# A change to a kernel

A Trainium2 kernel in raw Bass. Each change is traced through the code before it is run; then its result is given, and at the end why.

## The inputs

From the reference program:

~~~python
kernel_name = 'mk_prb_d2_jaxref_r8_741ee9'
~~~

The reference program's inputs, by name, type and shape:

~~~text
L0_attn_x: float32 [4, 1024, 128]
L0_attn_wq: float32 [128, 128]
L0_attn_bq: float32 [128]
L0_attn_wk: float32 [128, 128]
L0_attn_bk: float32 [128]
L0_attn_wv: float32 [128, 128]
L0_attn_bv: float32 [128]
L0_attn_wo: float32 [128, 128]
L0_attn_bo: float32 [128]
L0_ffn_router_w: float32 [7, 128]
L0_ffn_routing_bias: float32 [7]
L0_ffn_sw1: float32 [352, 128]
L0_ffn_sw2: float32 [128, 352]
L0_ffn_sw3: float32 [352, 128]
L0_ffn_ew1: float32 [7, 352, 128]
L0_ffn_ew2: float32 [7, 128, 352]
L0_ffn_ew3: float32 [7, 352, 128]
L1_attn_w_in: float32 [384, 128]
L1_attn_b_in: float32 [384]
L1_attn_w_out: float32 [128, 128]
L1_attn_b_out: float32 [128]
L1_ffn_theta: float32 [128, 128]
L1_ffn_phi: float32 [128, 128]
L1_ffn_theta_noise: float32 [128, 128]
L1_ffn_phi_noise: float32 [128, 128]
~~~

## The kernel

This version passes the check below. Parts that the changes do not touch are left out, as marked.

~~~python
from contextlib import ExitStack
import concourse.bass as bass
import numpy as np
from concourse import mybir
F32 = mybir.dt.float32
BF16 = mybir.dt.bfloat16
I32 = mybir.dt.int32
U32 = mybir.dt.uint32
ALU = mybir.AluOpType
ACT = mybir.ActivationFunctionType
AX = mybir.AxisListType.X
P = 128
B, N, D = 4, 1024, 128
H = 16
HD = D // H
NT = N // P
HEADS = B * H
GROUP = 4
GROUPS = HEADS // GROUP
PER_BATCH = H // GROUP
E, I = 7, 352
NE = E + 1
# ... lines 23 to 33 left out
JOBS = 7
SHARED = B * NT
PAIRS_OF_JOBS = (JOBS + 1) // 2
FIRST_JOBS, LAST_JOBS = 3, 12
TILES = JOBS * (LAST_JOBS - FIRST_JOBS + 1)
# ... lines 39 to 41 left out
ROUTED_JOBS = FIRST_JOBS + SHARED // JOBS
# ... lines 43 to 49 left out
AUX = 3
# ... lines 51 to 63 left out
class Chain:
    def __init__(self, eng, sem, base=0):
        self.eng, self.sem, self.count = eng, sem, base
    def step(self, instruction):
        instruction.then_inc(self.sem, 1)
        self.count += 1
    def wait(self):
        self.eng.wait_ge(self.sem, self.count)
class Order:
    def __init__(self, full, free, tiles):
        self.full, self.free, self.tiles = full, free, tiles
        self.made, self.turn, self.slot, self.of = 0, [0] * len(free), 0, {}
    def again(self):
        new = Order(self.full, self.free, self.tiles)
        new.made, new.turn, new.slot, new.of = self.made, list(self.turn), self.slot, dict(self.of)
        return new
    def begin(self, pe, key, slot=None):
        if slot is None:
            slot, self.slot = self.slot, (self.slot + 1) % RING
        if self.turn[slot]:
            pe.wait_ge(self.free[slot], self.turn[slot])
# ... lines 85 to 90 stand in the diff
        return self.tiles[slot]
    def release(self, key):
        return self.free[self.of[key][1]]
    def emptied(self, eng, key):
        _, slot, turn = self.of[key]
        eng.wait_ge(self.free[slot], turn + 1)
    def all_free(self, eng):
        for slot, turn in enumerate(self.turn):
            if turn:
                eng.wait_ge(self.free[slot], turn)
def build(nc, d):
    with ExitStack() as ctx, ExitStack() as scores_ctx, ExitStack() as room:
        left = lambda n, s, t=F32: ctx.enter_context(nc.sbuf_tensor(n, s, t))
        right = lambda n, s, t=F32: room.enter_context(nc.sbuf_tensor(n, s, t, side="right"))
        sem = lambda n: nc.alloc_semaphore(name=n)
        def packed(pack, alloc):
            out = {}
            for kind, widths in PACKS[pack].items():
                tile, at_col = alloc(f"{pack}_{kind}", [P, sum(widths.values())]), 0
                out[kind] = tile
                for n, width in widths.items():
                    out[n] = tile[:, at_col:at_col + width]
                    at_col += width
# ... lines 114 to 154 left out
        w13, w2 = right("w13", [P, NE, 2, I]), right("w2", [P, NE, 3, D])
        xj, xjt, yj = right("xj", [P, JOBS, D]), right("xjt", [P, JOBS * P]), right("yj", [P, JOBS, D])
        gate = right("gate", [P, JOBS, I])
        ht = right("ht", [P, JOBS, 3 * P])
        h1 = ht[:, :, 0:I]
# ... lines 160 to 173 left out
        psum = lambda c, n, s: c.enter_context(nc.psum_tensor(n, s, F32))
        ring = [psum(ctx, f"ring{i}", [P, N]) for i in range(RING)]
        with ExitStack() as own:
            pvb = [psum(own, f"pvb{i}", [P, 512]) for i in range(2)]
        with ExitStack() as own:
            aux = psum(own, "aux", [P, N])
        angles_in, early_in, fixed_in, limit_in, rows_in, cs_stored = (
            sem(n) for n in ("angles_in", "early_in", "fixed_in", "limit_in", "rows_in", "cs_stored"))
        reduced, trig_done, filled_const, ones_made, ones_stored, places_clear, zeroed, scaled = (
            sem(n) for n in ("reduced", "trig_done", "filled_const", "ones_made", "ones_stored", "places_clear",
                             "zeroed", "scaled"))
        dve_steps, held, flag_ready = sem("dve_steps"), sem("held"), sem("flag_ready")
        pool_steps = sem("pool_steps")
        ring_full = sem("ring_full")
        ring_free = [sem(f"ring_free{i}") for i in range(RING + 1)]
        x_in, x_half = [sem(f"x_in{i}") for i in range(2)], sem("x_half")
        xg_stored = [sem(f"xg_stored{i}") for i in range(2)]
        var_ready, std_ready, xn_ready = (sem(n) for n in ("var_ready", "std_ready", "xn_ready"))
        sq_ready, q_split, k_split, sump_ready = (
            sem(n) for n in ("sq_ready", "q_split", "k_split", "sump_ready"))
        root_first, q_ready, k_ready, sk_ready, qr_ready, q_half, first_stored, ang_steps = (
            sem(n) for n in ("root_first", "q_ready", "k_ready", "sk_ready", "qr_ready", "q_half", "first_stored",
                             "ang_steps"))
        q_stored, k_stored, sum_stored, v_stored = (
            sem(n) for n in ("q_stored", "k_stored", "sum_stored", "v_stored"))
        stk_in = [sem(f"stk_in{i}") for i in range(2)]
        val_in = [sem(f"val_in{i}") for i in range(GROUP)]
        root_done, exp_done, pv_done, ot_ready, turned, rden_ready, att_ready, att_out = (
            sem(n) for n in ("root_done", "exp_done", "pv_done", "ot_ready", "turned", "rden_ready", "att_ready",
# ... lines 203 to 211 stand in the diff
        q_split1, k_split1, q_stored1, k_stored1, v1_out, mixed, mag_half = (
            sem("b_" + n) for n in ("q_split", "k_split", "q_stored", "k_stored", "v", "mixed", "mag_half"))
        zeroed1, exp1_done, summed, inv_done, w_done, weighed = (
            sem("a1_" + n) for n in ("zeroed", "exp", "summed", "inv", "w", "weighed"))
        stk1_in = [sem(f"stk1_in{i}") for i in range(GROUP)]
        mag_root, mag_added, f_added, out_done = (sem("f_" + n) for n in ("mag_root", "mag_added", "added", "out"))
        g_in, g_s, g_copied, g_root, g_max, g_exp, g_turn, g_pt, g_pv, g_rd, g_att, g_out, g_slot = (
            sem("g_" + n) for n in ("in", "s", "copied", "root", "max", "exp", "turn", "pt", "pv", "rd", "att",
                                    "out", "slot"))
        g1_in, g1_s, g1_max, g1_neg, g1_exp, g1_free = (
            sem("g1_" + n) for n in ("in", "s", "max", "neg", "exp", "free"))
        Q, K = 0, 1
        first_order = Order(ring_full, ring_free, [*(r[:] for r in ring), aux[:]])
        rows_of = lambda name, lo, n: d[name][lo:lo + n, :].rearrange("(t p) c -> p t c", p=P)
        def load_tokens(sp, o, b):
            if b >= 2:
                sp.wait_ge(xg_stored[b % 2], 16 * (b // 2))
                o.emptied(sp, ("turn0", b - 2))
            sp.dma_start(x0[b % 2][:, :, :], rows_of("x", b * N, N)).then_inc(x_in[b % 2], 16)
        def load_first_tokens(sp):
            for i, done in enumerate((x_in[0], x_half)):
# ... lines 233 to 236 left out
        def store_stack(sp, layer, side, parts, b, done, lo=0, hi=P):
            dst = d[f"stack{layer}"][b * D + lo:b * D + hi]
            for part in range(3):
                n, r = 3 - part, PAIRS.index((0, part))
                src = bcast(parts[lo:hi, part, :], 1, n) if side == Q else parts[lo:hi, 0:n, :]
                sp.dma_start(dst[:, r:r + n, side, :], src).then_inc(done, 16)
# ... lines 243 to 246 left out
        def store_prepared(sp, o, b):
# ... lines 248 to 250 left out
            o.emptied(sp, ("v0", b))
# ... lines 252 to 263 left out
        def pe_turn0(pe, o, b):
            tile = o.begin(pe, ("turn0", b))
# ... lines 266 to 268 left out
            mm.then_inc(ring_full, 1)
        def pe_project0(pe, o, b, name):
            tile = o.begin(pe, (name + "0", b))
            o.emptied(pe, ("turn0", b))
            for cols in HALVES:
                mm = nc.tensor.matmul(tile[:, cols], early["w" + name + "0"], xt0[:, cols], start=True, stop=True)
            mm.then_inc(ring_full, 1)
        def pe_value0(pe, o, b):
            tile = o.begin(pe, ("v0", b))
# ... lines 278 to 280 left out
            mm.then_inc(ring_full, 1)
        def pe_route0(pe, o, b):
            tile = o.begin(pe, ("route0", b))
# ... lines 284 to 286 left out
            mm.then_inc(ring_full, 1)
        def pe_sums0(pe, o, b):
            tile = o.begin(pe, ("sums0", b))
            if b:
                pe.wait_ge(sq_ready, b)
            else:
                o.emptied(pe, ("q0", 0))
# ... lines 294 to 297 left out
            mm.then_inc(ring_full, 1)
# ... lines 299 to 323 left out
        def dve_keep_turned0(dve, o, b):
            tile = o.filled(dve, ("turn0", b))
            nc.vector.tensor_copy(xt0[:], tile).then_inc(o.release(("turn0", b)), 1)
        def dve_keep_q0(dve, o, b):
            tile = o.filled(dve, ("q0", b))
            dve.wait_ge(q_split, b)
            nc.vector.tensor_scalar(qf0[:], tile, -2.0, bq0s, ALU.mult, ALU.add).then_inc(o.release(("q0", b)), 1)
        def dve_keep_k0(dve, o, b):
            tile = o.filled(dve, ("k0", b))
            dve.wait_ge(k_split, b)
            nc.vector.tensor_scalar(kf0[:], tile, early["bk0"], None, ALU.add).then_inc(o.release(("k0", b)), 1)
        def dve_keep_v0(dve, o, b):
            tile = o.filled(dve, ("v0", b))
# ... lines 337 to 340 left out
            va.then_inc(o.release(("v0", b)), 1)
        def dve_keep_route0(dve, o, b):
            tile = o.filled(dve, ("route0", b))
            nc.vector.tensor_tensor(LG[:, b * NT:(b + 1) * NT, :], tile[:, 0:64].rearrange("p (t e) -> p t e", e=8)[:, :, 0:E],
                                    bcast(fixed["rb"], 1, NT), ALU.add).then_inc(o.release(("route0", b)), 1)
        def dve_keep_sums0(dve, o, b):
            tile = o.filled(dve, ("sums0", b))
            dve.wait_ge(sump_ready, b)
            nc.vector.tensor_copy(sums[:], tile[0:64, :]).then_inc(o.release(("sums0", b)), 1)
# ... lines 350 to 365 left out
        def pool_qk0(pool, o, chain, b):
            o.emptied(pool, ("sums0", b - 1))
            o.emptied(pool, ("q0", b))
            nc.gpsimd.tensor_tensor(sq[:], qf0[:], qf0[:], ALU.mult)
            o.emptied(pool, ("k0", b))
# ... lines 371 to 375 left out
        def pool_sums0(pool, o, chain, b):
            o.emptied(pool, ("sums0", b))
            pool.wait_ge(sum_stored, 32 * b)
            pool_split0(pool, chain, sums[:], sump, sump_ready)
        def act_first(act, o):
            act.wait_ge(var_ready, 1)
            nc.scalar.activation(rstd[:], mv[:, :, 1], ACT.Sqrt).then_inc(root_first, 1)
            tile = o.filled(act, ("turn0", 0))
            for cols in HALVES:
                cp = nc.scalar.activation(xt0[:, cols], tile[:, cols], ACT.Copy)
            cp.then_inc(o.release(("turn0", 0)), 1)
            act.wait_ge(scaled, 1)
            tile = o.filled(act, ("q0", 0))
            nc.scalar.activation(qf0[:], tile, ACT.Identity, bias=bq0s, scale=-2.0)
            nc.scalar.activation(qp0[:, 0, :], tile, ACT.Identity, bias=bq0s, scale=-2.0).then_inc(q_ready, 1)
            nc.scalar.activation(sq[:], tile, ACT.Square, bias=bq0s, scale=-2.0).then_inc(o.release(("q0", 0)), 1)
# ... lines 392 to 395 left out
            tile = o.filled(act, ("sums0", 0))
            nc.scalar.activation(sump[:, 0, :], tile[0:64, :], ACT.Copy)
            nc.scalar.activation(sums[:], tile[0:64, :], ACT.Copy).then_inc(o.release(("sums0", 0)), 1)
# ... lines 399 to 403 left out
        def dve_first(dve, o, chain):
            tile = o.filled(dve, ("k0", 0))
            nc.vector.tensor_scalar(kf0[:], tile, early["bk0"], None, ALU.add).then_inc(k_ready, 1)
            nc.vector.tensor_scalar(kp0[:, 0, :], tile, early["bk0"], None, ALU.add).then_inc(o.release(("k0", 0)), 1)
            o.emptied(dve, ("k0", 0))
# ... lines 409 to 414 left out
            o.emptied(dve, ("sums0", 0))
# ... lines 416 to 420 left out
        def load_stack0(sp, n, slot, done):
            for side in SIDES:
                load_half_stack0(sp, n, side, slot, done)
        def load_half_stack0(eng, n, side, slot, done):
            eng.dma_start(stk0[slot][side.start:side.start + SUM_ROW],
                          d["stack0"][n * HD:(n + 1) * HD].rearrange("e r s t -> (e r) s t")).then_inc(done, 16)
            eng.dma_start(stk0[slot][side.start + SUM_ROW:side.start + ROWS], d["sums0"][n]).then_inc(done, 16)
        def load_values(sp, n, place):
            sp.dma_start(val[place][:], d["v0"][n].rearrange("p (j w) -> p j w", w=VW)).then_inc(val_in[place], 16)
        def pe_scores0(pe, o, group, place, j):
            slot = place % 2
            if j == 0:
                pe.wait_ge(stk_in[slot], 64 * (2 * group + place // 2 + 1))
            tile = o.begin(pe, ("qk", group, place, j))
            for side, cols in zip(SIDES, HALVES):
# ... lines 436 to 448 stand in the diff
            for c in range(4):
                mm = nc.tensor.matmul(pvb[place % 2][32 * c:32 * c + VW, 0:256], val[place][:, j, :],
                                      S[place][:, j * N + c * 256:j * N + (c + 1) * 256],
                                      start=(j == 0), stop=(j == CH - 1))
            mm.then_inc(pv_done, 1)
        def pe_turn_out0(pe, group, place):
            pe.wait_ge(ot_ready, GROUP * group + place + 1)
            for t in range(2):
                mm = nc.tensor.transpose(pvb[place % 2][:, 256 + t * P:256 + (t + 1) * P],
                                         ot[:, t * P:(t + 1) * P], ident)
            mm.then_inc(turned, 1)
        def dve_keep_distances(dve, o, group, place, j):
            tile = o.filled(dve, ("qk", group, place, j))
            if group:
                dve.wait_ge(pv_done, CHG * (group - 1) + place * CH + j + 1)
# ... lines 464 to 466 left out
            nc.vector.tensor_scalar(S[place][:, j * N:(j + 1) * N], tile, 1e-12, None,
                                    ALU.max).then_inc(o.release(("qk", group, place, j)), 1)
        def dve_take_out(dve, group, place):
            dve.wait_ge(pv_done, CHG * group + (place + 1) * CH)
            nc.vector.tensor_copy(ot[:], pvb[place % 2][:, 0:256]).then_inc(ot_ready, 1)
        def dve_divide(dve, group, place):
            dve.wait_ge(turned, GROUP * group + place + 1)
            if place == 0:
                dve.wait_ge(att_out, 32 * group) if group else dve.wait_ge(places_clear, 16 * len(CLEARS))
            t = pvb[place % 2][:, 256:512].rearrange("p (k w) -> p k w", w=32)
            nc.vector.reciprocal(rden[:, place, :], t[:, :, HD]).then_inc(rden_ready, 1)
            dve.wait_ge(rden_ready, GROUP * group + place + 1)
            nc.vector.tensor_tensor(attg[:, :, place * HD:(place + 1) * HD], t[:, :, 0:HD],
                                    bcast(rden[:, place, :], 2, HD), ALU.mult).then_inc(att_ready, 1)
        def pool_store_out(pool, group):
            pool.wait_ge(att_ready, GROUP * (group + 1))
            for t in range(2):
                dst = d["att0"][group].rearrange("(c t p) w -> t p c w", c=4, t=2)[t]
                pool.dma_start(dst, attg[:, 4 * t:4 * t + 4, :]).then_inc(att_out, 16)
        def act_root(act, o, group, place):
            o.emptied(act, ("qk", group, place, CH - 1))
            nc.scalar.activation(S[place][:], S[place][:], ACT.Sqrt).then_inc(root_done, 1)
        def act_first_root(act, o, place):
            for j in range(1, CH, 2):
                o.emptied(act, ("qk", 0, place, j))
# ... lines 492 to 494 left out
        def act_exp0(act, group, place):
            act.wait_ge(root_done, GROUP * group + place + 1)
# ... lines 497 to 504 left out
        r_room = w2[:, 1:NE, :, :].rearrange("p e k c -> p (e k c)")
        r_end = [0]
        def part(rows, *shape):
            begin, r_end[0] = r_end[0], r_end[0] + int(np.prod(shape))
            assert r_end[0] <= (NE - 1) * 3 * D
            piece = r_room[0:rows, begin:r_end[0]]
# ... lines 511 to 517 left out
        tokens = w13[:, :, :, :].rearrange("p e a i -> p (e a i)")[:, 2 * I:2 * I + SHARED * D]
# ... lines 519 to 524 left out
        def pe_rank(pe, o):
            tile = o.begin(pe, ("rank", 0))
# ... lines 527 to 530 left out
            nc.tensor.matmul(tile[:, 512:512 + TOK * E], all_ones, one_hot, start=True, stop=True).then_inc(ring_full, 1)
        def dve_clip(dve, o):
            o.emptied(dve, ("route0", B - 1))
# ... lines 534 to 573 left out
        def dve_keep_ranks(dve, o):
            tile = o.filled(dve, ("rank", 0))
# ... lines 576 to 578 left out
            nc.vector.tensor_copy(run[0], counts).then_inc(o.release(("rank", 0)), 1)
        def dve_place(dve, o, chain):
            o.emptied(dve, ("rank", 0))
# ... lines 582 to 634 left out
        def load_own_tokens(sp):
            sp.dma_start(tokens.rearrange("p (t c) -> p t c", c=D), rows_of("xg", 0, B * N)).then_inc(tok_in, 16)
        def pool_place_tokens(pool):
# ... lines 638 to 640 left out
            for t in range(TOK):
                pool.indirect_dma_start(
                    out=d["xg"][:, :], out_offset=bass.IndirectOffsetOnAxis(ap=pos[:, t:t + 1], axis=0),
                    in_=tokens[:, t * D:(t + 1) * D], in_offset=None).then_inc(placed, 16)
        def load_shared_weights(sp):
            sp.dma_start(w13[:, 0:1, :, :], d["w13"][0:1].rearrange("e c a i -> c e a i")).then_inc(w_in, 16)
            sp.dma_start(w2[:, 0:1, :, :], d["w2"][0:1].rearrange("e p k c -> p e k c")).then_inc(w_in, 16)
        def load_other_weights(sp):
            sp.wait_ge(placed, 16 * TOK)
            sp.dma_start(w13[:, 1:NE, :, :], d["w13"][1:NE].rearrange("e c a i -> c e a i")).then_inc(w_rest, 16)
            sp.dma_start(w2[:, 1:NE, :, :], d["w2"][1:NE].rearrange("e p k c -> p e k c")).then_inc(w_rest, 16)
        def load_jobs(sp, o, v):
            if v > FIRST_JOBS:
                o.emptied(sp, ("tokens", v - 1))
            if v >= ROUTED_JOBS:
                sp.wait_ge(placed, 16 * TOK)
            first = (v - FIRST_JOBS) * JOBS
            sp.dma_start(xj[:, :, :], d["xg"][first * P:(first + JOBS) * P, :].rearrange("(j p) c -> p j c", p=P)
                         ).then_inc(xj_in, 16)
        def expert_of(pe, v, j):
            tile = (v - FIRST_JOBS) * JOBS + j
            if tile < SHARED:
                return 0
            return pe.value_load(expert[0:1, tile:tile + 1], min_val=0, max_val=E)
        def weights_of(tile, e, *rest):
            return tile[:, bass.ds(e, 1)] if not isinstance(e, int) else tile[:, e:e + 1]
        def pe_tokens(pe, o, v):
            tile = o.begin(pe, ("tokens", v))
            pe.wait_ge(xj_in, 16 * (v - FIRST_JOBS + 1))
# ... lines 670 to 688 stand in the diff
            for j in range(2 * i, min(2 * i + 2, JOBS)):
                for c in range(3):
# ... lines 691 to 706 stand in the diff
        def dve_keep_up(dve, o, v):
            for j in range(JOBS):
                tile = o.filled(dve, ("up", v, j))
                nc.vector.tensor_copy(h1[:, j, :], tile[:, 0:I]).then_inc(h1_done, 1)
                dve.wait_ge(h1_done, JOBS * (v - FIRST_JOBS) + j + 1)
                nc.vector.tensor_tensor(gate[:, j, :], h1[:, j, :], tile[:, 512:512 + I],
                                        ALU.mult).then_inc(o.release(("up", v, j)), 1)
        def act_tanh(act, o, v):
            o.emptied(act, ("up", v, JOBS - 1))
            nc.scalar.activation(h1, h1, ACT.Tanh, scale=0.5).then_inc(tanh_done, 1)
        def pool_hidden(pool, v):
            n = v - FIRST_JOBS + 1
            pool.wait_ge(tanh_done, n)
            nc.gpsimd.tensor_tensor(h1, h1, gate[:, :, :], ALU.mult).then_inc(part_done, 1)
            pool.wait_ge(part_done, n)
            nc.gpsimd.tensor_tensor(gate[:, :, :], gate[:, :, :], h1, ALU.add).then_inc(hid_done, 1)
        def dve_keep_hidden(dve, o, v, i):
            tile = o.filled(dve, ("hidden", v, i))
            pair = slice(2 * i, min(2 * i + 2, JOBS))
# ... lines 726 to 735 stand in the diff
            pool.dma_start(d["yg"][first * P:(first + JOBS) * P, :].rearrange("(j p) c -> p j c", p=P),
                           yj[:, :, :]).then_inc(y_stored, 16)
        Y_ALL = 16 * (LAST_JOBS - FIRST_JOBS + 1)
        def load_late(sp):
            sp.dma_start(late["full"][:], d["late_full"]).then_inc(late_in, 16)
            sp.dma_start(late["rows"][:], d["late_rows"].to_broadcast([P, 3 * D])).then_inc(late_in, 16)
            sp.dma_start(cs[:], d["cs"]).then_inc(late_in, 16)
        def load_residual(sp, b):
            sp.dma_start(X[b][:, :, :], rows_of("x", b * N, N)).then_inc(X_in, 16)
        def load_attention(sp, b):
# ... lines 746 to 765 left out
        def pe_turn_att(pe, o, b, slot):
            tile = o.begin(pe, ("aturn", b), slot)
# ... lines 768 to 772 left out
            mm.then_inc(ring_full, 1)
            yield
        def dve_keep_att(dve, o, b):
            tile = o.filled(dve, ("aturn", b))
            nc.vector.tensor_copy(att_t[:], tile).then_inc(o.release(("aturn", b)), 1)
        def pe_project_att(pe, o, b, slot):
            tile = o.begin(pe, ("awo", b), slot)
            pe.wait_ge(late_in, 48)
            o.emptied(pe, ("aturn", b))
# ... lines 782 to 786 left out
            mm.then_inc(ring_full, 1)
            yield
        def dve_add_att(dve, o, b):
            tile = o.filled(dve, ("awo", b))
            dve.wait_ge(based, b + 1)
            nc.vector.tensor_tensor(X[b][:, :, :], X[b][:, :, :], tile.rearrange("p (t c) -> p t c", c=D), ALU.add
                                    ).then_inc(o.release(("awo", b)), 1)
        def dve_add_shared(dve, o, b, t):
            if t == 0:
                dve.wait_ge(ysh_in, 16 * (b + 1))
                o.emptied(dve, ("awo", b))
# ... lines 798 to 815 left out
        def dve_normalise1(dve, o, b, t):
            if t == 0:
                dve.wait_ge(std1, b + 1)
                o.emptied(dve, ("aturn", b))
# ... lines 820 to 824 left out
        def pe_turn1(pe, o, b, slot):
            tile = o.begin(pe, ("turn1", b), slot)
# ... lines 827 to 831 left out
            mm.then_inc(ring_full, 1)
            yield
        def dve_keep_turned1(dve, o, b):
            tile = o.filled(dve, ("turn1", b))
            nc.vector.tensor_copy(xt1[:], tile).then_inc(o.release(("turn1", b)), 1)
        def pe_project1(pe, o, b, name, slot):
            tile = o.begin(pe, (name + "1", b), slot)
            o.emptied(pe, ("turn1", b))
# ... lines 840 to 843 left out
            mm.then_inc(ring_full, 1)
            yield
        def dve_keep_q1(dve, o, b):
            tile = o.filled(dve, ("q1", b))
            nc.vector.tensor_scalar(qf1, tile, late["bq1"], None, ALU.add).then_inc(o.release(("q1", b)), 1)
        def pool_split_q1(pool, o, chain, b):
            o.emptied(pool, ("q1", b))
            pool.wait_ge(q_stored1, 48 * b)
            pool_split0(pool, chain, qf1, qp1, q_split1)
        def dve_keep_k1(dve, o, b):
            tile = o.filled(dve, ("k1", b))
            nc.vector.tensor_scalar(kf1, tile, late["bk1"], None, ALU.add).then_inc(o.release(("k1", b)), 1)
        def dve_split_k1(dve, o, chain, b, i):
            if i == 0:
                o.emptied(dve, ("k1", b))
# ... lines 859 to 868 left out
        def pe_value1(pe, o, b, slot):
            tile = o.begin(pe, ("v1", b), slot)
# ... lines 871 to 875 left out
            mm.then_inc(ring_full, 1)
            yield
        def dve_keep_v1(dve, o, b):
            tile = o.filled(dve, ("v1", b))
            nc.vector.tensor_tensor(V1[b][:, :, :], tile.rearrange("p (t c) -> p t c", c=D),
                                    bcast(late["bv1"], 1, NT), ALU.add).then_inc(o.release(("v1", b)), 1)
        def pe_mix(pe, o, b, i, slot):
# ... lines 883 to 888 left out
            mm.then_inc(ring_full, 1)
            yield
        def dve_square_mix(dve, o, b, i):
# ... lines 892 to 894 left out
            nc.vector.tensor_copy(ri, parts).then_inc(o.release(("mix", b, i)), 1)
# ... lines 896 to 918 left out
        def pe_scores1(pe, o, n, i):
# ... lines 920 to 922 left out
            scores1(tile, n % GROUP, i).then_inc(ring_full, 1)
        def act_exp1(act, o, n, i):
# ... lines 925 to 928 left out
            elif i == 0:
                act.wait_ge(pv_done, CHG * (GROUPS - 1) + CH)
            if sum_by_act(n, i):
                if n >= 2 * GROUP:
                    act.wait_ge(w_done, n // GROUP - 1)
                nc.scalar.activation(EX[i // 2][:, i % 2, :], tile, ACT.Exp, scale=SCALE1,
                                     accum_out=den[n // GROUP % 2][:, n % GROUP, i:i + 1]
                                     ).then_inc(o.release(("qk1", n, i)), 1)
            else:
                nc.scalar.activation(EX[i // 2][:, i % 2, :], tile, ACT.Exp, scale=SCALE1
                                     ).then_inc(o.release(("qk1", n, i)), 1)
# ... lines 940 to 947 left out
        def dve_weigh(dve, u, sums_ready, count):
            side, b = u % 2, u // PER_BATCH
            dve.wait_ge(sums_ready, count)
            nc.vector.reciprocal(wsum[side][:], den[side][:]).then_inc(inv_done, 1)
            dve.wait_ge(inv_done, u + 1)
            nc.vector.tensor_tensor(wsum[side][:], wsum[side][:], den[side][:], ALU.mult).then_inc(w_done, 1)
# ... lines 954 to 959 left out
        def pe_turn_end(pe, o, b, slot):
# ... lines 961 to 966 left out
            mm.then_inc(ring_full, 1)
            yield
        def dve_keep_end(dve, o, b):
            tile = o.filled(dve, ("fturn", b))
            nc.vector.tensor_copy(fatt[:], tile).then_inc(o.release(("fturn", b)), 1)
        def pe_project_end(pe, o, b, slot):
# ... lines 973 to 979 left out
            mm.then_inc(ring_full, 1)
            yield
        def dve_add_end(dve, o, b):
            tile = o.filled(dve, ("fwo", b))
            dve.wait_ge(biased, b + 1)
            nc.vector.tensor_tensor(X[b][:, :, :], X[b][:, :, :], tile.rearrange("p (t c) -> p t c", c=D),
                                    ALU.add).then_inc(o.release(("fwo", b)), 1)
        def pe_turn_last(pe, o, half, slot):
# ... lines 988 to 992 left out
            mm.then_inc(ring_full, 1)
        def dve_keep_last(dve, o, half):
            tile = o.filled(dve, ("fturn", B - 1, half))
            nc.vector.tensor_copy(fatt[:, HALVES[half]], tile[:, 0:512]).then_inc(o.release(("fturn", B - 1, half)), 1)
        def pe_project_last(pe, o, half):
# ... lines 998 to 1002 left out
            mm.then_inc(ring_full, 1)
        def dve_add_last(dve, o, half):
            tile = o.filled(dve, ("fwo", B - 1, half))
            tokens_of = X[B - 1][:, 4 * half:4 * half + 4, :]
            nc.vector.tensor_tensor(tokens_of, tokens_of, tile[:, 0:512].rearrange("p (t c) -> p t c", c=D), ALU.add
                                    ).then_inc(o.release(("fwo", B - 1, half)), 1)
# ... lines 1009 to 1026 left out
        def general0(eng, which):
# ... lines 1028 to 1031 left out
            with eng.Fori(0, GROUPS) as u:
                with eng.Fori(0, GROUP) as h:
# ... lines 1034 to 1050 left out
                    for i in range(NT) if which in ("pe", "act", "dve") else ():
# ... lines 1052 to 1070 left out
                        if which == "dve":
# ... lines 1072 to 1079 left out
                            nc.vector.reciprocal(rden[:, 0, 0:1], pvb[0][:, HD:VW]).then_inc(g_rd, 1)
# ... lines 1081 to 1083 left out
                            nc.vector.tensor_scalar(attg[:, i, 0:HD], pvb[0][:, 0:HD], rden[:, 0, 0:1], None,
# ... lines 1085 to 1122 left out
        CHOOSE_ROUND, PLACE_ROUND, FIRST_PLACINGS = FIRST_JOBS, FIRST_JOBS + 1, 11
        ATT1_ROUND, ADD1_ROUND, TURN1_ROUND = LAST_JOBS + 1, LAST_JOBS + 2, GROUPS - 1
# ... lines 1125 to 1174 left out
        def _(pe):
            o = first_order
            pe.wait_ge(early_in, 16)
            tile = o.begin(pe, ("gram", 0))
            for i, w in enumerate((early["wq0"], early["wk0"], limit["gq1"], limit["gk1"])):
# ... lines 1180 to 1183 left out
            nc.tensor.matmul(tile[:, 512:516], limit["heads"], sizes[:], start=True, stop=True).then_inc(ring_full, 1)
# ... lines 1185 to 1187 left out
            tile = o.begin(pe, ("count", 0), AUX)
            pe.wait_ge(held, 2)
            nc.tensor.matmul(tile[0:1, 0:4], ones_col, within[:], start=True, stop=True).then_inc(ring_full, 1)
# ... lines 1191 to 1194 left out
            def general(pe):
# ... lines 1196 to 1198 left out
                    for name in "qk":
                        pe_project0(pe, o, b, name)
                    pe_value0(pe, o, b)
                    pe_route0(pe, o, b)
                    pe_sums0(pe, o, b)
                o.all_free(pe)
                general0(pe, "pe")
                pe.wait_ge(g_att, NT * HEADS + 1)
                pe_rank(pe, o)
                pe.wait_ge(routed, 1)
# ... lines 1209 to 1218 stand in the diff
                    pe_prepare1(pe, o, b)
                o.all_free(pe)
                for u in range(GROUPS):
                    general1(pe, "pe", u)
                pe.wait_ge(g1_exp, HEADS * NT)
                for b in range(B):
                    at_once(pe_turn_end(pe, o, b, None))
                    at_once(pe_project_end(pe, o, b, None))
            def fast(pe):
                o = fast_order
                for r in range(GROUPS):
                    e_up, e_down = [], []
# ... lines 1231 to 1237 stand in the diff
                        if 1 <= r < B and s == SUMS_AT:
                            pe_sums0(pe, o, r)
                        if EXPERTS_AT <= s < EXPERTS_AT + 2 * JOBS:
                            if s % 2 == 0 and FIRST_JOBS <= r <= LAST_JOBS:
                                e_up.append(expert_of(pe, r, len(e_up)))
                            if s % 2 == 1 and FIRST_JOBS < r <= LAST_JOBS + 1:
                                e_down.append(expert_of(pe, r - 1, len(e_down)))
                    if r:
                        pe_turn_out0(pe, r - 1, GROUP - 1)
                    if r < B - 1:
                        pe_turn0(pe, o, r + 1)
                        for name in "qk":
                            pe_project0(pe, o, r + 1, name)
                        pe_value0(pe, o, r + 1)
                        pe_route0(pe, o, r + 1)
                    if FIRST_JOBS < r <= LAST_JOBS + 1:
                        for i in range(PAIRS_OF_JOBS):
# ... lines 1255 to 1264 stand in the diff
                        at_once(pe_turn_att(pe, o, 0, None))
                        at_once(pe_project_att(pe, o, 0, None))
                    if r == TURN1_ROUND:
                        pe_prepare1(pe, o, 0)
                for place in range(GROUP):
                    if place == GROUP - 1:
# ... lines 1271 to 1277 stand in the diff
                    for s in range(H * NT):
                        if b or s >= RING:
                            pe_scores1(pe, o, b * H + s // NT, s % NT)
                        if b == 0 and s == LAST_TURN_AT:
                            pe_turn_out0(pe, GROUPS - 1, GROUP - 1)
                        if b:
                            if s == FTURN_AT:
                                turn_end = pe_turn_end(pe, o, b - 1, AUX)
                            if s in (FTURN_AT, FTURN_AT + 2):
                                next(turn_end)
                            if s == FWO_AT:
                                project_end = pe_project_end(pe, o, b - 1, AUX)
                            if FWO_AT <= s < FWO_AT + 4:
                                next(project_end)
                        if b + 1 < B:
                            if s == ATURN_AT:
                                if b == 0:
                                    pe.wait_ge(att_ready, HEADS)
                                turn_att = pe_turn_att(pe, o, b + 1, AUX)
                            if s in (ATURN_AT, ATURN_AT + 2):
                                next(turn_att)
                            if s == AWO_AT:
                                project_att = pe_project_att(pe, o, b + 1, AUX)
                            if AWO_AT <= s < AWO_AT + 4:
                                next(project_att)
                            if s == TURN1_AT:
                                turn = pe_turn1(pe, o, b + 1, AUX)
                            if s in (TURN1_AT, TURN1_AT + 3):
                                next(turn)
                            if s == Q1_AT:
                                project_q = pe_project1(pe, o, b + 1, "q", AUX)
                            if s in (Q1_AT, Q1_AT + 2):
                                next(project_q)
                            if s == K1_AT:
                                project_k = pe_project1(pe, o, b + 1, "k", AUX)
                            if s in (K1_AT, K1_AT + 2):
                                next(project_k)
                            if s == V1_AT:
                                value = pe_value1(pe, o, b + 1, AUX)
                            if V1_AT <= s < V1_AT + 4:
                                next(value)
                            for i, start in enumerate(MIX_AT):
                                if s == start:
                                    mix = pe_mix(pe, o, b + 1, i, AUX)
# ... lines 1322 to 1332 left out
        def _(sp):
# ... lines 1334 to 1337 left out
            for side, row in ((0, 0), (1, 3)):
                sp.dma_start(d["sums0"][:, row:row + 3, 1 - side, :],
# ... lines 1340 to 1345 left out
            def general(sp):
# ... lines 1347 to 1370 left out
                for v in range(FIRST_JOBS, LAST_JOBS + 1):
                    load_jobs(sp, o, v)
                sp.wait_ge(y_stored, Y_ALL)
# ... lines 1374 to 1382 left out
                for u in range(GROUPS):
# ... lines 1384 to 1388 left out
            def fast(sp):
# ... lines 1390 to 1402 left out
                for r in range(GROUPS):
                    for place in range(GROUP):
                        o.filled(sp, ("qk", r, place, CH - 1))
# ... lines 1406 to 1436 left out
                        if place == 1:
# ... lines 1438 to 1444 left out
                            if r == ADD1_ROUND:
                                sp.wait_ge(y_stored, Y_ALL)
# ... lines 1447 to 1453 left out
                for n in range(HEADS):
                    b, h = divmod(n, H)
                    if h == 0 and b + 1 < B:
                        if b == 0:
                            sp.wait_ge(pv_done, CHG * GROUPS)
# ... lines 1459 to 1525 left out
        def _(pool):
# ... lines 1527 to 1544 left out
            def general(pool):
# ... lines 1546 to 1557 left out
                pool.wait_ge(y_stored, Y_ALL)
# ... lines 1559 to 1569 left out
            def fast(pool):
# ... lines 1571 to 1574 left out
                for r in range(GROUPS):
# ... lines 1576 to 1587 left out
                    if r == ADD1_ROUND:
                        pool.wait_ge(y_stored, Y_ALL)
# ... lines 1590 to 1602 left out
                pool.wait_ge(att_out, 32 * GROUPS)
# ... lines 1604 to 1615 left out
        def _(dve):
# ... lines 1617 to 1629 left out
            for i, biases in enumerate((early["full"][:, -2:], limit["full"][:, -2:])):
# ... lines 1631 to 1639 left out
            tile = first_order.filled(dve, ("gram", 0))
            nc.vector.scalar_tensor_tensor(out=bias_part[:], in0=tile[:, 512:516], scalar=1.0 / 16.0, in1=sizes[:],
                                           op0=ALU.mult, op1=ALU.mult)
            nc.vector.tensor_copy(masked[:], tile[:, 0:4 * P]).then_inc(first_order.release(("gram", 0)), 1)
            first_order.emptied(dve, ("gram", 0))
# ... lines 1645 to 1660 left out
            tile = first_order.filled(dve, ("count", 0))
            nc.vector.tensor_reduce(counted_in[:], tile[0:1, 0:4], axis=AX, op=ALU.add
                                    ).then_inc(first_order.release(("count", 0)), 1)
            first_order.emptied(dve, ("count", 0))
# ... lines 1665 to 1699 left out
            def general(dve):
# ... lines 1701 to 1717 left out
                for v in range(FIRST_JOBS, LAST_JOBS + 1):
                    dve_keep_tokens(dve, o, v)
                    dve_keep_up(dve, o, v)
                    for i in range(PAIRS_OF_JOBS):
                        dve_keep_hidden(dve, o, v, i)
                    dve_keep_down(dve, o, v)
                dve.wait_ge(y_stored, Y_ALL)
# ... lines 1725 to 1729 left out
                for u in range(GROUPS):
# ... lines 1731 to 1734 left out
            def fast(dve):
# ... lines 1736 to 1738 left out
                for r in range(GROUPS):
# ... lines 1740 to 1749 left out
                        dve_divide(dve, r - 1, GROUP - 1)
                    if r < B - 1:
                        project0(o, r + 1)
                        if r + 2 < B:
                            measure0(chain, r + 2)
                        else:
                            dve_clip(dve, o)
                    if FIRST_JOBS < r <= LAST_JOBS + 1:
                        for i in range(PAIRS_OF_JOBS):
# ... lines 1759 to 1768 stand in the diff
                    if r == PLACE_ROUND:
                        for _ in range(FIRST_PLACINGS):
                            next(placing)
                    if r == PLACE_ROUND + 1:
                        at_once(placing)
                    if r == ATT1_ROUND:
                        dve_keep_att(dve, o, 0)
                        dve_add_att(dve, o, 0)
                    if r == ADD1_ROUND:
# ... lines 1778 to 1780 left out
                for place in range(GROUP - 1):
                    dve_take_out(dve, GROUPS - 1, place)
                    dve_divide(dve, GROUPS - 1, place)
                for b in range(B):
                    for s in range(H * NT):
                        n, i = b * H + s // NT, s % NT
                        dve_fold(dve, o, n, i)
                        if b == 0 and s == LAST_OUT_AT:
                            dve_take_out(dve, GROUPS - 1, GROUP - 1)
                        if b == 0 and s == LAST_DIVIDE_AT:
                            dve_divide(dve, GROUPS - 1, GROUP - 1)
# ... lines 1792 to 1830 left out
def kernel(L0_attn_x, L0_attn_wq, L0_attn_bq, L0_attn_wk, L0_attn_bk, L0_attn_wv, L0_attn_bv,
# ... lines 1832 to 1837 left out
    w_in = np.asarray(L1_attn_w_in).reshape(H, 3, HD, D)
# ... lines 1839 to 1841 left out
    w2 = np.concatenate([np.asarray(L0_ffn_sw2)[None], np.asarray(L0_ffn_ew2)])
    w13 = np.stack([w1, w3], axis=1).transpose(0, 3, 1, 2)
    w2c = np.zeros((NE, 3 * P, D), np.float32)
    w2c[:, :I] = w2.transpose(0, 2, 1)
# ... lines 1846 to 1850 left out
    arrays = {
# ... lines 1852 to 1857 left out
        "w13": w13, "w2": w2c,
        "wq1": w_in[:, 0].reshape(D, D).T, "wk1": w_in[:, 1].reshape(D, D).T,
        "wv1": w_in[:, 2].reshape(D, D).T, "wo1": np.asarray(L1_attn_w_out).T,
# ... lines 1861 to 1879 left out
    for layer in "01":
        d["stack" + layer] = nc.dram_tensor("stack" + layer, (HEADS * HD, len(PAIRS), 2, N), BF16,
# ... lines 1882 to 1887 left out
    d["att0"] = nc.dram_tensor("att0", (GROUPS, N, GROUP * HD), F32, kind="Internal").ap()
# ... lines 1889 to 1892 left out
~~~

## The check

Each version is built for the chip and then run in the instruction-level simulator with its race detector on. The run must end, and the outputs must be finite and agree with the reference within bounds. A version can fail by a data race, a semaphore race, a deadlock, NaN or inf, wrong values, a read of memory that it has not written, or a refusal by the build. The simulator fills memory that was never written with NaN and refuses most reads of bytes that still belong to an earlier tile.

## Change 1, to the kernel above

~~~diff
--- before.py
+++ after.py
@@ -85,6 +85,11 @@
         self.of[key] = (self.made, slot, self.turn[slot])
         self.made, self.turn[slot] = self.made + 1, self.turn[slot] + 1
         return self.tiles[slot]
+    def begin_apart(self, pe, key, slot):
+        if self.turn[slot]:
+            pe.wait_ge(self.free[slot], self.turn[slot])
+        self.of[key] = (None, slot, self.turn[slot])
+        self.turn[slot] += 1
     def filled(self, eng, key):
         made, slot, _ = self.of[key]
         eng.wait_ge(self.full, made + 1)
@@ -203,9 +208,9 @@
                              "att_out"))
         router_in, clipped, odds_ready, chosen, routed, tok_in, placed = (
             sem("r_" + n) for n in ("router_in", "clipped", "odds_ready", "chosen", "routed", "tok_in", "placed"))
-        w_in, w_rest, xj_in, h1_done, gate_done, tanh_done, part_done, hid_done, y_out, y_stored = (
-            sem("j_" + n) for n in ("w_in", "w_rest", "xj_in", "h1_done", "gate_done", "tanh_done", "part_done",
-                                    "hid_done", "y_out", "y_stored"))
+        w_in, w_rest, xj_in, h1_done, tanh_done, part_done, hid_done, down_done, y_stored = (
+            sem("j_" + n) for n in ("w_in", "w_rest", "xj_in", "h1_done", "tanh_done", "part_done", "hid_done",
+                                    "down_done", "y_stored"))
         late_in, X_in, at_in, ysh_in, yro_in = (sem("b_" + n) for n in ("late_in", "X_in", "at_in", "ysh_in", "yro_in"))
         based, att_added, shared_added, routed_added, var1, std1, xn1_ready, biased = (
             sem("b_" + n) for n in ("based", "att_added", "shared_added", "routed_added", "var", "std", "xn", "biased"))
@@ -436,13 +441,15 @@
                 mm = nc.tensor.matmul(tile[:, cols], stk0[slot][side, K, j * P:(j + 1) * P], stk0[slot][side, Q, cols],
                                       start=True, stop=True)
             mm.then_inc(ring_full, 1)
-        def pe_values0(pe, group, place, j):
+        def pe_values0(pe, o, group, place, j):
             if j == 0:
                 pe.wait_ge(val_in[place], 16 * (group + 1))
                 if place >= 2:
                     pe.wait_ge(att_ready, GROUP * group + place - 1)
                 elif group:
                     pe.wait_ge(att_ready, GROUP * (group - 1) + place + 3)
+                    if FIRST_JOBS < group <= LAST_JOBS + 1:
+                        o.emptied(pe, ("down", group - 1))
                 else:
                     pe.wait_ge(filled_const, 2)
                 pe.wait_ge(exp_done, GROUP * group + place + 1)
@@ -670,19 +677,19 @@
             for j in range(JOBS):
                 mm = nc.tensor.transpose(tile[:, j * P:(j + 1) * P], xj[:, j, :], ident)
             mm.then_inc(ring_full, 1)
-        def pe_up(pe, o, v, e):
-            o.emptied(pe, ("tokens", v))
-            if v == FIRST_JOBS:
-                pe.wait_ge(w_in, 32)
-            if v == ROUTED_JOBS:
-                pe.wait_ge(w_rest, 32)
-            for j in range(JOBS):
-                tile = o.begin(pe, ("up", v, j))
-                for side in range(2):
-                    mm = nc.tensor.matmul(tile[:, side * 512:side * 512 + I], xjt[:, j * P:(j + 1) * P],
-                                          weights_of(w13, e[j])[:, :, side, :].rearrange("p o i -> p (o i)"),
-                                          start=True, stop=True)
-                mm.then_inc(ring_full, 1)
+        def pe_up(pe, o, v, j, e):
+            if j == 0:
+                o.emptied(pe, ("tokens", v))
+                if v == FIRST_JOBS:
+                    pe.wait_ge(w_in, 32)
+                if v == ROUTED_JOBS:
+                    pe.wait_ge(w_rest, 32)
+            tile = o.begin(pe, ("up", v, j))
+            for side in range(2):
+                mm = nc.tensor.matmul(tile[:, side * 512:side * 512 + I], xjt[:, j * P:(j + 1) * P],
+                                      weights_of(w13, e[j])[:, :, side, :].rearrange("p o i -> p (o i)"),
+                                      start=True, stop=True)
+            mm.then_inc(ring_full, 1)
         def pe_hidden(pe, o, v, i):
             pe.wait_ge(hid_done, v - FIRST_JOBS + 1)
             tile = o.begin(pe, ("hidden", v, i))
@@ -691,16 +698,25 @@
                     at_col, width = (j % 2) * 512 + c * P, min(P, I - c * P)
                     mm = nc.tensor.transpose(tile[0:width, at_col:at_col + P], gate[:, j, c * P:c * P + width], ident)
             mm.then_inc(ring_full, 1)
-        def pe_down(pe, o, v, e):
-            tile = o.begin(pe, ("down", v))
-            o.emptied(pe, ("hidden", v, PAIRS_OF_JOBS - 1))
-            for j in range(JOBS):
-                for c in range(3):
-                    width = min(P, I - c * P)
-                    mm = nc.tensor.matmul(tile[:, j * P:(j + 1) * P], ht[0:width, j, c * P:(c + 1) * P],
-                                          weights_of(w2, e[j])[0:width, :, c, :].rearrange("p o n -> p (o n)"),
-                                          start=(c == 0), stop=(c == 2))
-            mm.then_inc(ring_full, 1)
+        def pe_down(pe, o, v, j, e):
+            if j == 0:
+                o.begin_apart(pe, ("down", v), AUX)
+            if j % 2 == 0:
+                o.emptied(pe, ("hidden", v, j // 2))
+            at_col = j % 4 * P
+            for c in range(3):
+                width = min(P, I - c * P)
+                mm = nc.tensor.matmul(pvb[j // 4][:, at_col:at_col + P], ht[0:width, j, c * P:(c + 1) * P],
+                                      weights_of(w2, e[j])[0:width, :, c, :].rearrange("p o n -> p (o n)"),
+                                      start=(c == 0), stop=(c == 2))
+            if j == JOBS - 1:
+                mm.then_inc(down_done, 1)
+        def pe_jobs(pe, o, r, e_down, e_up):
+            for j in range(JOBS + 1):
+                if j < JOBS and FIRST_JOBS < r <= LAST_JOBS + 1:
+                    pe_down(pe, o, r - 1, j, e_down)
+                if j and FIRST_JOBS <= r <= LAST_JOBS:
+                    pe_up(pe, o, r, j - 1, e_up)
         def dve_keep_tokens(dve, o, v):
             tile = o.filled(dve, ("tokens", v))
             nc.vector.tensor_copy(xjt[:], tile[:, 0:JOBS * P]).then_inc(o.release(("tokens", v)), 1)
@@ -726,10 +742,12 @@
             nc.vector.tensor_copy(ht[:, pair, :], tile.rearrange("p (j w) -> p j w", w=512)[:, 0:pair.stop - pair.start, 0:3 * P]
                                   ).then_inc(o.release(("hidden", v, i)), 1)
         def dve_keep_down(dve, o, v):
-            tile = o.filled(dve, ("down", v))
+            dve.wait_ge(down_done, v - FIRST_JOBS + 1)
             dve.wait_ge(y_stored, 16 * (v - FIRST_JOBS))
-            nc.vector.tensor_copy(yj[:, :, :], tile[:, 0:JOBS * P].rearrange("p (j c) -> p j c", c=D)
-                                  ).then_inc(o.release(("down", v)), 1)
+            for i, n in enumerate((4, JOBS - 4)):
+                last = nc.vector.tensor_copy(yj[:, 4 * i:4 * i + n, :],
+                                             pvb[i][:, 0:n * P].rearrange("p (j c) -> p j c", c=D))
+            last.then_inc(o.release(("down", v)), 1)
         def pool_store_jobs(pool, o, v):
             o.emptied(pool, ("down", v))
             first = (v - FIRST_JOBS) * JOBS
@@ -1209,10 +1227,12 @@
                 for v in range(FIRST_JOBS, LAST_JOBS + 1):
                     e = [expert_of(pe, v, j) for j in range(JOBS)]
                     pe_tokens(pe, o, v)
-                    pe_up(pe, o, v, e)
+                    for j in range(JOBS):
+                        pe_up(pe, o, v, j, e)
                     for i in range(PAIRS_OF_JOBS):
                         pe_hidden(pe, o, v, i)
-                    pe_down(pe, o, v, e)
+                    for j in range(JOBS):
+                        pe_down(pe, o, v, j, e)
                 for b in range(B):
                     at_once(pe_turn_att(pe, o, b, None))
                     at_once(pe_project_att(pe, o, b, None))
@@ -1231,7 +1251,7 @@
                     for s in range(CHG):
                         place, j = divmod(s, CH)
                         if r:
-                            pe_values0(pe, r - 1, place, j)
+                            pe_values0(pe, o, r - 1, place, j)
                             if j == 3 and place:
                                 pe_turn_out0(pe, r - 1, place - 1)
                         pe_scores0(pe, o, r, place, j)
@@ -1255,10 +1275,9 @@
                             pe_hidden(pe, o, r - 1, i)
                     if FIRST_JOBS <= r <= LAST_JOBS:
                         pe_tokens(pe, o, r)
-                    if FIRST_JOBS < r <= LAST_JOBS + 1:
-                        pe_down(pe, o, r - 1, e_down)
-                    if FIRST_JOBS <= r <= LAST_JOBS:
-                        pe_up(pe, o, r, e_up)
+                    if r > FIRST_JOBS:
+                        pe.wait_ge(att_ready, GROUP * r)
+                    pe_jobs(pe, o, r, e_down, e_up)
                     if r == CHOOSE_ROUND:
                         pe_rank(pe, o)
                     if r == ATT1_ROUND:
@@ -1271,7 +1290,7 @@
                         for i in range(RING):
                             pe_scores1(pe, o, 0, i)
                     for j in range(CH):
-                        pe_values0(pe, GROUPS - 1, place, j)
+                        pe_values0(pe, o, GROUPS - 1, place, j)
                         if j == 3 and place:
                             pe_turn_out0(pe, GROUPS - 1, place - 1)
                 for b in range(B):
@@ -1759,10 +1778,10 @@
                             dve_keep_hidden(dve, o, r - 1, i)
                     if FIRST_JOBS <= r <= LAST_JOBS:
                         dve_keep_tokens(dve, o, r)
+                    if FIRST_JOBS <= r <= LAST_JOBS:
+                        dve_keep_up(dve, o, r)
                     if FIRST_JOBS < r <= LAST_JOBS + 1:
                         dve_keep_down(dve, o, r - 1)
-                    if FIRST_JOBS <= r <= LAST_JOBS:
-                        dve_keep_up(dve, o, r)
                     if r == CHOOSE_ROUND:
                         at_once(dve_choose(dve, chain))
                         dve_keep_ranks(dve, o)
~~~

### Trace

1. Hunks in order.
 - `Order.begin_apart`: waits `free[slot]`, records `(None, slot, turn)`, advances `turn`, and leaves `made` alone.
 - Semaphores: `gate_done` and `y_out` go, `down_done` comes.
 - `pe_values0`: takes `o`; places 0 and 1 also wait for `("down", group - 1)` to be emptied.
 - `pe_up`: one job per call.
 - `pe_down`: one job per call, output in `pvb[j // 4]`, with `down_done` on the last job.
 - `pe_jobs`: interleaves down of round r-1 with up of round r.
 - `dve_keep_down`: waits `down_done`, copies two PSUM banks to `yj`.
 - General path: calls in loops.
 - Fast path, PE: `pe.wait_ge(att_ready, GROUP * r)`, then `pe_jobs`. Fast path, DVE: `dve_keep_up` now before `dve_keep_down`.

2. Bookkeeping of `begin_apart`. `pvb` and `aux` come from two successive `own` stacks, so `aux` reuses the two banks of `pvb0` and `pvb1`; `AUX = 3` is the matching slot. `first_order` used it once for `("count", 0)`, so `turn[3]` is 1 at the start. Down for v=3 waits `free[3] >= 1`, is recorded with turn 1, and is emptied at 2. v=4 waits 2; v=12 has turn 10 and is emptied at 11. The first later `AUX` user, `pe_turn_att` for batch 1, waits 11. Each down gives one increment, from `last.then_inc(o.release(("down", v)), 1)`, so the counts agree. Does the `None` reach arithmetic? Only `filled` uses `made`; the printed users of the down key are `release` and `emptied`, which ignore it. `ring_full` gets no increment from down and `made` does not advance, so later counts stay aligned.

3. `down_done`: the increment sits on j=6, the third matmul. v=3 makes it 1 and v=12 makes it 10; the wait is `v - FIRST_JOBS + 1`, also 1 to 10. One producer, PE, in order. Whether a left-out line still names `gate_done` or `y_out` cannot be seen; no printed line does.

4. Shapes and banks. For j=0..3 the columns are 0, 128, 256, 384 of `pvb[0]`; for j=4..6 they are 0, 128, 256 of `pvb[1]`. Each output is 128 columns of fp32 inside one 2 KiB bank. `ht[0:width, j, c*P:(c+1)*P]` gives 128 output partitions for widths 128, 128, 96, and `w2` has the same rows. Could `start` of job j+1 damage job j? The Trainium skill's PSUM page says `first_mm` clears bits over the bank, not data; job j has finished its three matmuls by then, and the interleaved up goes to ring banks. The data stays. The copies read 512 and 384 columns into `yj[:, 0:4]` and `yj[:, 4:7]`: all written, one PSUM input each, fp32, legal on this engine.

5. Can down overwrite attention results in `pvb`? In round r=4, the loop runs values of group 3, then `pe_turn_out0(pe, 3, 3)`. The DVE reads of group 3 end with `dve_divide(dve, 3, 3)`, whose increment takes `att_ready` to 16. PE then waits `GROUP * r` = 16. `dve_take_out` precedes each divide through the `ot_ready`/`turned` chain. In round 13 the wait is 52, the divide of group 12 place 3. Closed on both banks, so no collision there.

6. Can values of the next group overwrite down before DVE reads it? Round 5 begins with `pe_values0(pe, o, 4, 0, 0)`; group 4 meets `FIRST_JOBS < group` and waits for `("down", 3)`, exactly the down computed in round 4. Place 1 waits too. Group 13 waits for down 12; group 14 has none. Places 2 and 3 follow in PE order. The wait precedes the first write to either bank.

7. Stale contents. Values write only rows `32 * c` to `32 * c + VW`, while `dve_take_out` copies all 128 rows. The other rows may now hold down results, which are finite; after the transpose they land in columns `w` beyond `HD`, and `dve_divide` reads only `0:HD` and `HD`. Values open with `start=(j == 0)`, so the bits left by down are cleared. Harmless.

8. The DVE swap is the serious suspicion: `h1 = ht[:, :, 0:I]`, and `dve_keep_up(r)` writes `h1[:, j, :]` while `pe_down(r-1)` reads `ht[:, j, :]`. Formerly the full down was awaited first. Now `pe_jobs` issues down 0; down 1, up 0; down 2, up 1; ...; down 6, up 5; up 6. `o.filled(dve, ("up", v, j))` waits for the increment of up j, issued after down j. The Trainium skill's TensorE page says matmuls start and complete in program order, so down j has finished reading its slice when DVE writes it. First trip: up 0 follows down 0 and 1. Middle: up 3 follows down 4. Last: up 6 follows down 6. `act_tanh` waits for up 6 to be emptied, so the whole-tile rewrite is also after every down.

9. `gate[:, j, :]` is rewritten by `dve_keep_up(r)`, and `pe_hidden(r-1)` reads it. All four hidden calls precede `pe_jobs` on PE, so the same order holds. The Pool reads of `gate` and `h1` ended before `hid_done`, which `pe_hidden` awaited.

10. Does down read `ht` too early? Even j waits for hidden `j // 2`: j=0 pair 0, j=2 pair 1, j=4 pair 2, j=6 pair 3 (a single job). Odd j shares its pair's wait. Every slice is covered.

11. Deadlock. In round r DVE runs divide, hidden 0..3, tokens, ups 0..6, down. PE runs hidden, tokens, the `att_ready` wait, then the mix. The divide comes before hidden on DVE, so the `att_ready` wait is met without PE going further. Down needs only hidden emptied and `free[3]` from the previous round. Ups take ring slots that DVE frees in the same order. `dve_keep_down` waits `down_done` after the last up, and PE's down 6 precedes up 6. Its `y_stored` wait is for the store of v-1, whose input was released a round earlier. Round 3 has only ups; round 13 only downs; rounds 14 and 15 wait 56 and 60, given by their own early divides.

12. Weights. Round 7 is `ROUTED_JOBS`: the `w_rest` wait now sits after down 1 of v=6. Those tiles are 21..27, shared expert 0, so `w2[:, 0:1]` was covered by `w_in`. Down of v=7 runs in round 8, after the wait. The `w_rest` loads wait on `placed`, which `load_jobs` for v=7 also waited for before PE's tokens; no printed dependence leads back to down. The Pool's own ordering of stores is left out.

13. `yj`: only the second copy increments. The Trainium skill calls VectorE's queue strict FIFO, and the next op does not start until the pipe empties, so the later copy's completion covers the first. `y_stored` protects the previous store.

14. General path: down v follows hidden v; the next down waits for release; up of v+1 follows down of v on PE, so `ht` is safe. `general0` reads of `pvb` are bounded by the `g_att` wait, and `o.all_free(pe)` later covers slot 3.

15. No fault follows from the printed lines. The riskiest access is the DVE write of `h1[:, j, :]` over operands of down; the order in `pe_jobs` with `o.filled(dve, ("up", v, j))` closes it. What remains is left-out code, chiefly Pool order and unseen uses of removed names. The forecast is a pass.

Verdict before the run: it passes the check (chance of passing: 90 in 100).

### Result

The version passed the check. It also gave the right result on a Trainium2 chip.

## Why change 1 passed

A near version read memory that it had not written, or went out of bounds:

~~~text
RuntimeError: Attempt to read data for psum tensor pvb0 (id: 4) accessed memory that's potentially conflicting with
  - aux (line 179, 
~~~

From that version to this one:

~~~diff
--- before.py
+++ after.py
@@ -704,8 +704,8 @@
             if j % 2 == 0:
                 o.emptied(pe, ("hidden", v, j // 2))
-            tile = aux[:]
+            at_col = j % 4 * P
             for c in range(3):
                 width = min(P, I - c * P)
-                mm = nc.tensor.matmul(tile[:, j * P:(j + 1) * P], ht[0:width, j, c * P:(c + 1) * P],
+                mm = nc.tensor.matmul(pvb[j // 4][:, at_col:at_col + P], ht[0:width, j, c * P:(c + 1) * P],
                                       weights_of(w2, e[j])[0:width, :, c, :].rearrange("p o n -> p (o n)"),
                                       start=(c == 0), stop=(c == 2))
@@ -744,8 +744,9 @@
         def dve_keep_down(dve, o, v):
             dve.wait_ge(down_done, v - FIRST_JOBS + 1)
-            tile = aux[:]
             dve.wait_ge(y_stored, 16 * (v - FIRST_JOBS))
-            nc.vector.tensor_copy(yj[:, :, :], tile[:, 0:JOBS * P].rearrange("p (j c) -> p j c", c=D)
-                                  ).then_inc(o.release(("down", v)), 1)
+            for i, n in enumerate((4, JOBS - 4)):
+                last = nc.vector.tensor_copy(yj[:, 4 * i:4 * i + n, :],
+                                             pvb[i][:, 0:n * P].rearrange("p (j c) -> p j c", c=D))
+            last.then_inc(o.release(("down", v)), 1)
         def pool_store_jobs(pool, o, v):
             o.emptied(pool, ("down", v))
~~~

The easiest place to break is the sharing of two PSUM banks between attention output and the down product. `dve_take_out` reads all 128 rows of `pvb[place % 2][:, 0:256]`, while `pe_values0` writes only rows `32 * c` to `32 * c + VW`. The rows between keep whatever was last written there, now down results.

The line that keeps this right is `pvb[j // 4][:, at_col:at_col + P]`: down writes under the same tensors that attention reads. The near version wrote `tile = aux[:]` instead, and its message refuses a read of `pvb0` as conflicting with `aux`. The reader is not named; likely it is `dve_take_out` reaching the rows between. The deciding rule comes from the check and the message: most reads are refused where the bytes belong to another tensor. Before the change, down took a ring tile, so it left these banks alone.

The leftover values do no harm in the passing version: after the transpose they fall in columns that `dve_divide` does not read. In time, `pe.wait_ge(att_ready, GROUP * r)` keeps down off unread attention results, and `o.emptied(pe, ("down", group - 1))` keeps the next values off unread down results. Whether the near version's bytes would be right on a chip was not run.

The trace in hindsight. The forecast was right. Steps 5, 6 and 7 decided it: the two waits, and the rows that values leave alone. Step 7 found the near version's likely read, but judged only its values, not which tensor owned the bytes.

Step 13 is false in "the next op does not start until the pipe empties". The Trainium skill's VectorE page says an op that is not held starts earlier; both copies start at partition 0 in both memories, so by its model the second is not held. The FIFO queue remains as its ground.

The other counts recompute: `free[3]` stands at 11 after the last down, `att_ready` waits run 16 to 60, up j follows down j. Steps 3, 12 and 14 leaned on left-out lines. The result settles step 3's doubt over removed names.

To carry over. When a result moves into PSUM banks that two tensors share, check under which tensor's name it is written and whether any later read through the other name covers bytes that were not rewritten, as well as the waits in both directions.
